# A change to a kernel

A Trainium2 kernel in raw Bass. Each change is traced through the code before it is run; then its result is given, and at the end why.

## The inputs

The reference program's inputs, by name, type and shape:

~~~text
x: float32 [64, 128, 256]
ctx_768: float32 [64, 128, 192]
L0_xattn_Wq: float32 [256, 1024]
L0_xattn_Wkv: float32 [192, 2048]
L0_xattn_Wproj: float32 [1024, 256]
L0_xattn_bproj: float32 [256]
L0_ffn_gate_w: float32 [8, 256]
L0_ffn_expert_w: float32 [8, 256, 256]
L0_ffn_expert_b: float32 [8, 256]
L0_ffn_combine_w: float32 [256, 256]
~~~

## The kernel

This version passes the check below.

~~~python
from contextlib import ExitStack
import concourse.bass as bass
from concourse import mybir
P = 128
F32 = mybir.dt.float32
F32R = mybir.dt.float32r
U32 = mybir.dt.uint32
ALU = mybir.AluOpType
ACT = mybir.ActivationFunctionType
AX_X = mybir.AxisListType.X
HALF = 64
HEAD_PAIRS = 8
SLOTS = HEAD_PAIRS
EPS = 1e-5
JOBS = [
    (0, "mid", "combine", 0, -3),
    (0, "late", "expert", 3, -2),
    (1, "mid", "value", 2, 0),
    (1, "late", "expert", 4, -2),
    (2, "mid", "value", 3, 0),
    (2, "late", "expert", 5, -2),
    (3, "mid", "turn_x1", 0, -1),
    (3, "late", "expert", 6, -2),
    (4, "mid", "gate", 0, -1),
    (4, "mid", "turn_x", 0, 1),
    (4, "late", "expert", 7, -2),
    (5, "mid", "turn_gate", 0, -1),
    (5, "mid", "value", 0, 1),
    (5, "late", "expert", 0, -1),
    (6, "mid", "value", 1, 1),
    (6, "late", "expert", 1, -1),
    (7, "mid", "turn_mixed", 0, -2),
    (7, "late", "expert", 2, -1),
]
BANKS = 3
PER_PAIR = {"expert": 8, "value": 4, "turn_x": 1, "turn_x1": 1, "gate": 1, "turn_gate": 1,
            "turn_mixed": 1, "combine": 1}
def plus(j, n):
    return j + n if n else j
def nth(j, per, k):
    return plus(j * per if per != 1 else j, k + 1)
def exists(j, pairs):
    return not isinstance(j, int) or 0 <= j < pairs
def wait(eng, sem, count):
    if not isinstance(count, int) or count > 0:
        eng.wait_ge(sem, count)
def steps(eng, pairs, step):
    for i in (-1, 0, 1, 2, 3):
        step(i, i % 2)
    with eng.Fori(4, pairs - 3, 2) as i:
        step(i, 0)
        step(i + 1, 1)
    for i in (pairs - 2, pairs - 1, pairs, pairs + 1, pairs + 2):
        step(i, i % 2)
def xattn_moe_kernel(nc, x, ctxT, wq, wkv, wkv_rest, wproj, bproj, gateT, expertT, expert_b, combineT, out):
    pairs = x.shape[0] // (2 * P)
    C = x.shape[1]
    D = wq.shape[1]
    E = gateT.shape[1]
    N2 = 2 * P
    x_pairs = x.rearrange("(j t p) c -> j p t c", t=2, p=P)
    out_pairs = out.rearrange("(j t p) c -> j p t c", t=2, p=P)
    with ExitStack() as stack:
        def sb(name, shape, dt=F32):
            return stack.enter_context(nc.sbuf_tensor(name, shape, dt))
        def sem(name):
            return stack.enter_context(nc.semaphore(name))
        def hilo(name, shape):
            return [sb(name + "_hi", shape, F32R), sb(name + "_lo", shape, F32R)]
        wq_s = hilo("wq_s", [P, 2, D])
        wkv0_s = hilo("wkv0_s", [P, 2 * D])
        wkvr_s = hilo("wkvr_s", [P, 2 * D])
        wproj_s = hilo("wproj_s", [P, HEAD_PAIRS, C])
        wexp_s = hilo("wexp_s", [P, 2, E * C])
        wcomb_s = hilo("wcomb_s", [P, 2, C])
        wgate = sb("wgate", [P, 2, P], F32R)
        gate_raw = sb("gate_raw", [P, 2, E])
        ebias = sb("ebias", [P, E * C])
        pbias = sb("pbias", [P, C])
        ident = sb("ident", [P, P])
        minus_half = sb("minus_half", [P, 2])
        eps = sb("eps", [P, 2])
        expert_no = sb("expert_no", [P, E])
        x_raw = sb("x_raw", [P, 2, C])
        c_raw = sb("c_raw", [P, 2, N2])
        xT = [hilo(f"xT{b}", [P, 2, N2]) for b in range(2)]
        cT = [(sb(f"cT{b}_hi", [P, 2, N2], F32R), sb(f"cT{b}_lo", [P, N2], F32R)) for b in range(2)]
        v_s = hilo("v_s", [P, 2, D])
        q_s = [hilo(f"q_s{b}", [P, N2]) for b in range(2)]
        k_s = [hilo(f"k_s{b}", [P, 2, N2]) for b in range(2)]
        probs = [sb(f"probs{b}", [P, 4, P]) for b in range(2)]
        pT_s = hilo("pT_s", [P, 4 * P])
        o_s = [hilo(f"o_s{b}", [P, 2, P]) for b in range(2)]
        later = sb("later", [P, 4, 2 * C])
        x1, xb, outb = (lambda y: (y[0:2], y[2], y[3]))([later[:, n, :].rearrange("p (t c) -> p t c", t=2)
                                                       for n in range(4)])
        x1T = [hilo(f"x1T{b}", [P, 2, N2]) for b in range(2)]
        mT_s = hilo("mT_s", [P, 2, N2])
        gate_s = sb("gate_s", [P, N2])
        scratch = sb("scratch", [P, 2, 2048])
        z = [scratch[:, 0, 0:512], scratch[:, 0, 512:1024]]
        th = [scratch[:, 0, 1024:1536], scratch[:, 0, 1536:2048]]
        acc = scratch[:, 1, 0:512]
        weighted = scratch[:, 1, 512:1024]
        mixed = scratch[:, 1, 1024:1536].rearrange("p (t c) -> p t c", t=2)
        xn2 = scratch[:, 1, 1536:2048].rearrange("p (t c) -> p t c", t=2)
        stats = [sb(f"stats{n}", [P, 2, 6]) for n in (1, 2)]
        mv = [sb(f"mv{n}", [P, 2, 2]) for n in (1, 2)]
        var_eps = [sb(f"var_eps{n}", [P, 2]) for n in (1, 2)]
        rstd = [sb(f"rstd{n}", [P, 2]) for n in (1, 2)]
        neg_max = [sb(f"neg_max{b}", [P, 4]) for b in range(2)]
        sums = [sb(f"sums{b}", [P, 4]) for b in range(2)]
        inv_sums = [sb(f"inv_sums{b}", [P, 4]) for b in range(2)]
        logits = sb("logits", [P, 2, E])
        top8 = sb("top8", [P, 2, 8])
        top_at = sb("top_at", [P, 2, 8], U32)
        top_atf = sb("top_atf", [P, 2, 2])
        neg_top = sb("neg_top", [P, 2])
        gate_exp = sb("gate_exp", [P, 2, 8])
        gate_sum = sb("gate_sum", [P, 2])
        gate_inv = sb("gate_inv", [P, 2])
        top_w = sb("top_w", [P, 2, 2])
        chosen = sb("chosen", [P, 4, E])
        route_w = [sb(f"route_w{b}", [P, 2, E]) for b in range(2)]
        qk_ps = stack.enter_context(nc.psum_tensor("qk_ps", [P, 512], F32))
        s_ps = stack.enter_context(nc.psum_tensor("s_ps", [P, 512], F32))
        pT_ps = stack.enter_context(nc.psum_tensor("pT_ps", [P, 512], F32))
        o_ps = stack.enter_context(nc.psum_tensor("o_ps", [P, 512], F32))
        proj_ps = stack.enter_context(nc.psum_tensor("proj_ps", [P, 512], F32))
        gen_ps = [stack.enter_context(nc.psum_tensor(f"gen_ps{b}", [P, 512], F32)) for b in range(BANKS)]
        x_in, c_in, xres_in, gate_in, bias_in, out_stored = (
            sem(n) for n in ("x_in", "c_in", "xres_in", "gate_in", "bias_in", "out_stored"))
        w_in = [sem(f"w_in{n}") for n in range(7)]
        const_a, const_b, zeroed = sem("const_a"), sem("const_b"), sem("zeroed")
        w_hi, w_lo_dve, w_lo_pool, gate_w_ready = (
            sem(n) for n in ("w_hi", "w_lo_dve", "w_lo_pool", "gate_w_ready"))
        qk_made, s_made, pT_made, o_made, proj_made = (
            sem(n) for n in ("qk_made", "s_made", "pT_made", "o_made", "proj_made"))
        made = {k: sem("made_" + k) for k in PER_PAIR}
        qk_hi, exp_done, pT_hi, o_hi, ctx_hi, tanh_done, tanh_plus, gate_exp_done = (
            sem(n) for n in ("qk_hi", "exp_done", "pT_hi", "o_hi", "ctx_hi", "tanh_done", "tanh_plus", "gate_exp_done"))
        hi_of = {k: sem("hi_" + k) for k in ("value", "turn_x", "turn_x1", "turn_mixed")}
        qk_lo, max_done, inv_done, pT_lo, o_lo, x1_done, xn_done, xn2_done, silu_done = (
            sem(n) for n in ("qk_lo", "max_done", "inv_done", "pT_lo", "o_lo", "x1_done", "xn_done",
                             "xn2_done", "silu_done"))
        drained = {k: sem("drained_" + k) for k in PER_PAIR}
        bn_done = [sem(f"bn_done{n}") for n in (1, 2)]
        mv_done = [sem(f"mv_done{n}") for n in (1, 2)]
        top_done, route_step, route_done = sem("top_done"), sem("route_step"), sem("route_done")
        ctx_rest = sem("ctx_rest")
        ctx_lo, probs_done, xb_done, mix_step, mix_done, mixed_done = (
            sem(n) for n in ("ctx_lo", "probs_done", "xb_done", "mix_step", "mix_done", "mixed_done"))
        eps_done = [sem(f"eps_done{n}") for n in (1, 2)]
        rstd_done = [sem(f"rstd_done{n}") for n in (1, 2)]
        block = stack.enter_context(nc.Block())
        def jobs(u, position, i):
            for n, (slot, pos, kind, k, off) in enumerate(JOBS):
                if slot == u and pos == position and exists(plus(i, off), pairs):
                    yield kind, k, plus(i, off), off, n % BANKS
        def bank_free(pe, i, n):
            m = n
            while True:
                m -= BANKS
                step_back = -(m // len(JOBS))
                _, _, kind, k, off = JOBS[m % len(JOBS)]
                j = plus(i, off - step_back)
                if exists(j, pairs):
                    pe.wait_ge(drained[kind], nth(j, PER_PAIR[kind], k))
                    return
                if isinstance(i, int) and i - step_back < -1:
                    return
        raw = [scratch[:, 0, :], scratch[:, 1, :], ebias[:, :], later[:, :, :].rearrange("p n c -> p (n c)"),
               scratch[:, 0, :], scratch[:, 1, :], later[:, 3, :]]
        WEIGHTS = [
            (wq.rearrange("(a p) n -> p a n", p=P), raw[0].rearrange("p (a n) -> p a n", a=2)),
            (wkv[0:P, :], raw[1]),
            (wkv_rest, raw[2]),
            (wproj.rearrange("(g p) n -> p g n", p=P), raw[3].rearrange("p (g n) -> p g n", g=HEAD_PAIRS)),
            (expertT[0:P, :], raw[4]),
            (expertT[P:2 * P, :], raw[5]),
            (combineT.rearrange("(a p) n -> p a n", p=P), raw[6].rearrange("p (a n) -> p a n", a=2)),
        ]
        flat = lambda ap, s: ap.rearrange(s)
        whole = slice(0, 2 * D)
        SPLIT = [
            (0, whole, *[flat(w[:, :, :], "p a n -> p (a n)") for w in wq_s]),
            (1, whole, *[w[:, :] for w in wkv0_s]),
            (2, whole, *[w[:, :] for w in wkvr_s]),
            (3, whole, *[flat(w[:, :, :], "p g n -> p (g n)") for w in wproj_s]),
        ]
        for a in range(2):
            for q in range(4):
                cols = slice(q * 512, (q + 1) * 512)
                SPLIT.append((4 + a, cols, *[w[:, a, cols] for w in wexp_s]))
        SPLIT.append((6, slice(0, 2 * C), *[flat(w[:, :, :], "p a n -> p (a n)") for w in wcomb_s]))
        BY_VECTOR, EXPERTS_SPLIT = 3, len(SPLIT) - 1
        QSCALE = float(HALF) ** -0.5
        def weight_hi(act, n):
            which, cols, hi, _ = SPLIT[n]
            act.wait_ge(w_in[which], 16)
            act.activation(hi, raw[which][:, cols], ACT.Copy, scale=QSCALE if n == 0 else 1.0).then_inc(w_hi, 1)
        def weight_lo(eng, n, done):
            eng.wait_ge(w_hi, n + 1)
            which, cols, hi, lo = SPLIT[n]
            if n == 0:
                eng.scalar_tensor_tensor(out=lo, in0=raw[0], scalar=QSCALE, in1=hi.bitcast(F32),
                                         op0=ALU.mult, op1=ALU.subtract).then_inc(done, 1)
            else:
                rows = HALF if n == 2 else P
                eng.tensor_tensor(lo[0:rows, :], raw[which][0:rows, cols], hi[0:rows, :].bitcast(F32),
                                  ALU.subtract).then_inc(done, 1)
        @block.sync
        def _(sp):
            def load_x(j):
                wait(sp, made["turn_x"], j)
                sp.dma_start(x_raw[:, :, :], x_pairs[j]).then_inc(x_in, 16)
            def load_ctx(j):
                wait(sp, ctx_hi, j)
                wait(sp, ctx_lo, j)
                wait(sp, ctx_rest, j)
                sp.dma_start(c_raw[:, :, :], ctxT[j].rearrange("p (a n) -> p a n", a=2)).then_inc(c_in, 16)
            def load_weights(n):
                if n in (4, 5):
                    sp.wait_ge(w_lo_dve, n - 3)
                elif n == 6:
                    sp.wait_ge(w_lo_pool, 1)
                of, to = WEIGHTS[n]
                sp.dma_start(to, of).then_inc(w_in[n], 16)
            load_x(0)
            load_ctx(0)
            for n in range(4):
                load_weights(n)
            sp.dma_start(gate_raw[:, :, :], gateT.rearrange("(a p) e -> p a e", p=P)).then_inc(gate_in, 16)
            sp.dma_start(pbias[:, :], bproj.partition_broadcast(P)).then_inc(bias_in, 16)
            load_weights(4)
            load_weights(5)
            sp.wait_ge(w_lo_dve, BY_VECTOR)
            sp.dma_start(ebias[:, :], expert_b.partition_broadcast(P)).then_inc(bias_in, 16)
            load_weights(6)
            def step(i, par):
                if exists(plus(i, -3), pairs):
                    sp.wait_ge(drained["combine"], i - 2)
                    sp.dma_start(out_pairs[i - 3], outb[:, :, :]).then_inc(out_stored, 16)
                if exists(i, pairs):
                    wait(sp, x1_done, i)
                    sp.dma_start(xb[:, :, :], x_pairs[i]).then_inc(xres_in, 16)
                if exists(i + 2, pairs):
                    load_ctx(i + 2)
                    load_x(i + 2)
            steps(sp, pairs, step)
            sp.wait_ge(out_stored, 16 * pairs)
        @block.tensor
        def _(pe):
            def products(out_ap, terms, start=True, stop=True, skip=False):
                for n, (l, r) in enumerate(terms):
                    mm = pe.matmul(out_ap, l, r, start=start and n == 0, stop=stop and n == len(terms) - 1,
                                   skip_group_check=skip)
                return mm
            def three(lhs, rhs, pick_l, pick_r):
                return [(pick_l(lhs[a]), pick_r(rhs[b])) for a, b in ((0, 0), (0, 1), (1, 0))]
            def queries_keys(j, p, par):
                if p == 0:
                    pe.wait_ge(drained["turn_x"], nth(j, 1, 0))
                if isinstance(j, int) and j == 0 and p == 0:
                    pe.wait_ge(w_hi, BY_VECTOR)
                    pe.wait_ge(w_lo_dve, BY_VECTOR)
                wait(pe, qk_lo, nth(j, HEAD_PAIRS, p - 1))
                cols = slice(p * P, (p + 1) * P)
                bank = qk_ps
                terms = []
                for a in range(2):
                    terms += three(wq_s, xT[par], lambda w: w[:, a, cols], lambda y: y[:, a, :])
                products(bank[:, 0:N2], terms)
                hi, lo = cT[par]
                products(bank[:, N2:2 * N2], [
                    (wkv0_s[0][:, cols], hi[:, 0, :]), (wkv0_s[0][:, cols], lo[:, :]), (wkv0_s[1][:, cols], hi[:, 0, :]),
                    (wkvr_s[0][:, cols], hi[:, 1, :]), (wkvr_s[1][:, cols], hi[:, 1, :]),
                ]).then_inc(qk_made, 1)
            def scores(j, p):
                pe.wait_ge(qk_lo, nth(j, HEAD_PAIRS, p))
                wait(pe, exp_done, nth(j, HEAD_PAIRS, p - 1))
                for t in range(2):
                    mm = products(s_ps[:, t * N2:(t + 1) * N2], three(
                        q_s[p % 2], k_s[p % 2], lambda q: q[:, t * P:(t + 1) * P], lambda k: k[:, t, :]))
                mm.then_inc(s_made, 1)
            def turn_probs(j, p):
                pe.wait_ge(probs_done, nth(j, HEAD_PAIRS, p))
                wait(pe, pT_lo, nth(j, HEAD_PAIRS, p - 1))
                for k in range(4):
                    mm = pe.transpose(pT_ps[:, k * P:(k + 1) * P], probs[p % 2][:, k, :], ident[:, :])
                mm.then_inc(pT_made, 1)
            def attend(j, p):
                pe.wait_ge(pT_lo, nth(j, HEAD_PAIRS, p))
                if p % 4 == 0:
                    pe.wait_ge(drained["value"], nth(j, 4, 2 * (p // 4) + 1))
                wait(pe, o_lo, nth(j, HEAD_PAIRS, p - 1))
                for t in range(2):
                    mm = products(o_ps[:, t * N2:(t + 1) * N2], three(
                        v_s, pT_s, lambda v: v[:, t, p * P:(p + 1) * P], lambda q: q[:, t * N2:(t + 1) * N2]))
                mm.then_inc(o_made, 1)
            def project(j, p):
                pe.wait_ge(o_lo, nth(j, HEAD_PAIRS, p))
                if p == 0:
                    wait(pe, x1_done, j)
                    if isinstance(j, int) and j == 0:
                        pe.wait_ge(w_lo_pool, 1)
                for t in range(2):
                    mm = products(proj_ps[:, t * C:(t + 1) * C], three(
                        o_s[p % 2], wproj_s, lambda o: o[:, t, :], lambda w: w[:, p, :]),
                        start=p == 0 and t == 0, stop=p == HEAD_PAIRS - 1, skip=True)
                mm.then_inc(proj_made, 1)
            def value(j, m, bank, par):
                c, t = m // 2, m % 2
                pe.wait_ge(ctx_lo, nth(j, 1, 0))
                pe.wait_ge(ctx_rest, nth(j, 1, 0))
                if isinstance(j, int) and j == 0 and m == 0:
                    pe.wait_ge(w_hi, BY_VECTOR)
                    pe.wait_ge(w_lo_dve, BY_VECTOR)
                hi, lo = cT[par]
                rows = slice(t * P, (t + 1) * P)
                cols = slice(D + c * 512, D + (c + 1) * 512)
                return products(bank[:, :], [
                    (hi[:, 0, rows], wkv0_s[0][:, cols]), (lo[:, rows], wkv0_s[0][:, cols]),
                    (hi[:, 0, rows], wkv0_s[1][:, cols]),
                    (hi[:, 1, rows], wkvr_s[0][:, cols]), (hi[:, 1, rows], wkvr_s[1][:, cols])])
            def turn(src, bank):
                for t in range(2):
                    for a in range(2):
                        mm = pe.transpose(bank[:, a * N2 + t * P:a * N2 + (t + 1) * P],
                                          src[:, t, a * P:(a + 1) * P], ident[:, :])
                return mm
            def gate(j, bank, par):
                pe.wait_ge(drained["turn_x1"], nth(j, 1, 0))
                if isinstance(j, int) and j == 0:
                    pe.wait_ge(gate_w_ready, 2)
                return products(bank[:, 0:N2], [(wgate[:, a, :], part[:, a, :]) for a in range(2) for part in x1T[par]])
            def turn_gate(j, bank):
                pe.wait_ge(drained["gate"], nth(j, 1, 0))
                for t in range(2):
                    mm = pe.transpose(bank[:, t * P:(t + 1) * P], gate_s[:, t * P:(t + 1) * P], ident[:, :])
                return mm
            def expert(j, k, bank, par):
                t, c = k // 4, k % 4
                if isinstance(j, int) and j == 0 and k == 0:
                    pe.wait_ge(w_lo_pool, EXPERTS_SPLIT - BY_VECTOR)
                terms = []
                for a in range(2):
                    terms += three(x1T[par], wexp_s, lambda y: y[:, a, t * P:(t + 1) * P],
                                   lambda w: w[:, a, c * 512:(c + 1) * 512])
                return products(bank[:, :], terms)
            def combine(j, bank):
                pe.wait_ge(drained["turn_mixed"], nth(j, 1, 0))
                if isinstance(j, int) and j == 0:
                    pe.wait_ge(w_lo_pool, len(SPLIT) - BY_VECTOR)
                for t in range(2):
                    terms = []
                    for a in range(2):
                        terms += three(mT_s, wcomb_s, lambda m: m[:, a, t * P:(t + 1) * P], lambda w: w[:, a, :])
                    mm = products(bank[:, t * C:(t + 1) * C], terms)
                return mm
            def general(i, u, position, par):
                for n, (slot, pos, kind, k, off) in enumerate(JOBS):
                    j = plus(i, off)
                    if slot != u or pos != position or not exists(j, pairs):
                        continue
                    bank_free(pe, i, n)
                    bank, jp = gen_ps[n % BANKS], (par + off) % 2
                    if kind == "expert":
                        mm = expert(j, k, bank, jp)
                    elif kind == "value":
                        mm = value(j, k, bank, jp)
                    elif kind == "turn_x":
                        pe.wait_ge(xn_done, nth(j, 1, 0))
                        mm = turn(x_raw, bank)
                    elif kind == "turn_x1":
                        pe.wait_ge(xn2_done, nth(j, 1, 0))
                        mm = turn(xn2, bank)
                    elif kind == "turn_mixed":
                        pe.wait_ge(mixed_done, nth(j, 2, 1))
                        mm = turn(mixed, bank)
                    elif kind == "gate":
                        mm = gate(j, bank, jp)
                    elif kind == "turn_gate":
                        mm = turn_gate(j, bank)
                    else:
                        mm = combine(j, bank)
                    mm.then_inc(made[kind], 1)
            pe.wait_ge(const_b, 1)
            def step(i, par):
                now, before, nxt = exists(i, pairs), exists(plus(i, -1), pairs), exists(i + 1, pairs)
                for u in range(SLOTS):
                    if now:
                        scores(i, u)
                    if u == 0 and before:
                        turn_probs(i - 1, 7)
                    if u > 0 and now:
                        turn_probs(i, u - 1)
                    if u < 6 and now:
                        queries_keys(i, u + 2, par)
                    if u >= 6 and nxt:
                        queries_keys(i + 1, u - 6, (par + 1) % 2)
                    general(i, u, "mid", par)
                    if u < 2 and before:
                        project(i - 1, 6 + u)
                    if u >= 2 and now:
                        project(i, u - 2)
                    if u == 0 and before:
                        attend(i - 1, 7)
                    if u > 0 and now:
                        attend(i, u - 1)
                    general(i, u, "late", par)
            steps(pe, pairs, step)
        def previous_expert(i, u):
            for slot, _, kind, k, off in JOBS:
                if kind == "expert" and slot == (u - 1) % SLOTS:
                    off -= u == 0
                    if exists(plus(i, off), pairs):
                        return k, plus(i, off), off
            return None
        @block.scalar
        def _(act):
            def split_hi(sem_in, count, pieces, done):
                act.wait_ge(sem_in, count)
                for to, of in pieces:
                    last = act.copy(to, of)
                last.then_inc(done, 1)
            def keys_values_ctx(j, par):
                act.wait_ge(c_in, (j + 1) * 16)
                wait(act, made["value"], nth(j, 4, 3 - 8))
                wait(act, qk_made, nth(j, HEAD_PAIRS, 7 - 16))
                act.copy(cT[par][0][:, :, :], c_raw[:, :, :]).then_inc(ctx_hi, 1)
            def exps(j, p):
                act.wait_ge(max_done, nth(j, HEAD_PAIRS, p))
                wait(act, pT_made, nth(j, HEAD_PAIRS, p - 2))
                wait(act, inv_done, nth(j, HEAD_PAIRS, p - 2))
                for k in range(4):
                    last = act.activation(probs[p % 2][:, k, :], s_ps[:, k * P:(k + 1) * P], ACT.Exp,
                                          bias=neg_max[p % 2][:, k:k + 1], accum_out=sums[p % 2][:, k:k + 1])
                last.then_inc(exp_done, 1)
            def qk(j, p):
                wait(act, s_made, nth(j, HEAD_PAIRS, p - 2))
                bank, kh = qk_ps, k_s[p % 2][0]
                split_hi(qk_made, nth(j, HEAD_PAIRS, p), [
                    (q_s[p % 2][0][:, :], bank[:, 0:N2]),
                    (kh[0:HALF, :, 0:P], bank[0:HALF, N2:].rearrange("p (t n) -> p t n", t=2)),
                    (kh[HALF:P, :, P:N2], bank[HALF:P, N2:].rearrange("p (t n) -> p t n", t=2))], qk_hi)
            def pT(j, p):
                wait(act, o_made, nth(j, HEAD_PAIRS, p - 1))
                split_hi(pT_made, nth(j, HEAD_PAIRS, p), [(pT_s[0][:, :], pT_ps[:, :])], pT_hi)
            def attended(j, p):
                wait(act, proj_made, nth(j, HEAD_PAIRS, p - 2))
                bank, oh = o_ps[:, :].rearrange("p (t n) -> p t n", t=2), o_s[p % 2][0]
                split_hi(o_made, nth(j, HEAD_PAIRS, p), [
                    (oh[0:HALF, :, :], bank[0:HALF, :, 0:P]), (oh[HALF:P, :, :], bank[HALF:P, :, P:N2])], o_hi)
            def tanh(j, k):
                act.wait_ge(drained["expert"], nth(j, 8, k))
                wait(act, mix_done, nth(j, 8, k - 2))
                act.activation(th[k % 2], z[k % 2], ACT.Tanh, scale=0.5).then_inc(tanh_done, 1)
            def tanh_plus_one(j, k):
                act.wait_ge(tanh_done, nth(j, 8, k))
                act.activation(th[k % 2], th[k % 2], ACT.Copy, bias=1.0).then_inc(tanh_plus, 1)
            def general(i, u, par):
                for kind, k, j, off, b in jobs(u, "mid", i):
                    bank, jp = gen_ps[b], (par + off) % 2
                    if kind == "value":
                        c, t = k // 2, k % 2
                        wait(act, o_made, nth(j, HEAD_PAIRS, 3 + 4 * c - 8))
                        split_hi(made[kind], nth(j, 4, k), [(v_s[0][:, t, c * 512:(c + 1) * 512], bank[:, :])], hi_of[kind])
                    elif kind in ("turn_x", "turn_x1", "turn_mixed"):
                        if kind == "turn_x":
                            to = xT[jp][0]
                            wait(act, qk_made, nth(j, HEAD_PAIRS, 7 - 16))
                        elif kind == "turn_x1":
                            to = x1T[jp][0]
                            wait(act, made["expert"], nth(j, 8, 7 - 16))
                        else:
                            to = mT_s[0]
                            wait(act, made["combine"], plus(j, 0))
                        split_hi(made[kind], nth(j, 1, 0), [(to[:, :, :].rearrange("p a n -> p (a n)"), bank[:, :])],
                                 hi_of[kind])
            def gate_exps(j):
                act.wait_ge(top_done, nth(j, 1, 0))
                for t in range(2):
                    last = act.activation(gate_exp[:, t, :], top8[:, t, :], ACT.Exp,
                                          bias=neg_top[:, t:t + 1], accum_out=gate_sum[:, t:t + 1])
                last.then_inc(gate_exp_done, 1)
            def step(i, par):
                now, before, nxt = exists(i, pairs), exists(plus(i, -1), pairs), exists(i + 1, pairs)
                for u in range(SLOTS):
                    if u == 0 and before:
                        pT(i - 1, 7)
                    if u > 0 and now:
                        pT(i, u - 1)
                    if now:
                        exps(i, u)
                    if u == 6 and before:
                        gate_exps(i - 1)
                    e = previous_expert(i, u)
                    if u == 3 and nxt:
                        keys_values_ctx(i + 1, (par + 1) % 2)
                    if u < 6 and now:
                        qk(i, u + 2)
                    if u >= 6 and nxt:
                        qk(i + 1, u - 6)
                    if e is not None:
                        tanh(e[1], e[0])
                    general(i, u, par)
                    if e is not None:
                        tanh_plus_one(e[1], e[0])
                    if u == 0 and before:
                        attended(i - 1, 7)
                    if u > 0 and now:
                        attended(i, u - 1)
                    if isinstance(i, int) and i == -1 and u in (0, 3, 4):
                        weight_hi(act, (0, 3, 4).index(u))
                    if isinstance(i, int) and i == -1 and u == 7:
                        weight_hi(act, 3)
                        act.wait_ge(gate_in, 16)
                        act.copy(wgate[:, :, 0:E], gate_raw[:, :, :]).then_inc(gate_w_ready, 1)
                    if isinstance(i, int) and i == 0:
                        weight_hi(act, 4 + u)
                    if isinstance(i, int) and i == 1 and u == 0:
                        weight_hi(act, EXPERTS_SPLIT)
            act.wait_ge(zeroed, 2)
            steps(act, pairs, step)
        @block.vector
        def _(dve):
            def split_lo(hi_sem, count, pieces, done):
                dve.wait_ge(hi_sem, count)
                for lo, of, hi in pieces:
                    last = dve.tensor_tensor(lo, of, hi.bitcast(F32), ALU.subtract)
                last.then_inc(done, 1)
            def norm_stats(j, n, src):
                for t in range(2):
                    dve.bn_stats(stats[n][:, t, :], src[:, t, :]).then_inc(bn_done[n], 1)
            def stats_ready(j, n):
                dve.wait_ge(bn_done[n], nth(j, 2, 1))
                wait(dve, (xn_done, xn2_done)[n], plus(j, 0))
            def norm_merge(j, n):
                for t in range(2):
                    dve.bn_aggr(mv[n][:, t, :], stats[n][:, t, :]).then_inc(mv_done[n], 1)
            def normalise(j, n, src, to, done):
                dve.wait_ge(rstd_done[n], nth(j, 1, 0))
                for t in range(2):
                    last = dve.tensor_scalar(to[:, t, :], src[:, t, :], mv[n][:, t, 0:1], rstd[n][:, t:t + 1],
                                             ALU.subtract, ALU.mult)
                last.then_inc(done, 1)
            def rest_lo(j, par):
                dve.wait_ge(ctx_hi, nth(j, 1, 0))
                rest = cT[par][0][HALF:P, 1, :]
                dve.tensor_tensor(rest, c_raw[HALF:P, 1, :], rest.bitcast(F32), ALU.subtract).then_inc(ctx_rest, 1)
            def row_max(j, p):
                dve.wait_ge(s_made, nth(j, HEAD_PAIRS, p))
                wait(dve, exp_done, nth(j, HEAD_PAIRS, p - 2))
                dve.tensor_reduce(neg_max[p % 2][:, :], s_ps[:, :].rearrange("p (k n) -> p k n", k=4), AX_X,
                                  ALU.max, negate=True).then_inc(max_done, 1)
            def inverse(j, p):
                dve.wait_ge(exp_done, nth(j, HEAD_PAIRS, p))
                wait(dve, probs_done, nth(j, HEAD_PAIRS, p - 2))
                dve.reciprocal(inv_sums[p % 2][:, :], sums[p % 2][:, :]).then_inc(inv_done, 1)
            def qk(j, p):
                bank, (kh, kl) = qk_ps, k_s[p % 2]
                split_lo(qk_hi, nth(j, HEAD_PAIRS, p), [
                    (q_s[p % 2][1][:, :], bank[:, 0:N2], q_s[p % 2][0][:, :]),
                    (kl[0:HALF, :, 0:P], bank[0:HALF, N2:].rearrange("p (t n) -> p t n", t=2), kh[0:HALF, :, 0:P]),
                    (kl[HALF:P, :, P:N2], bank[HALF:P, N2:].rearrange("p (t n) -> p t n", t=2), kh[HALF:P, :, P:N2])],
                    qk_lo)
            def pT(j, p):
                split_lo(pT_hi, nth(j, HEAD_PAIRS, p), [(pT_s[1][:, :], pT_ps[:, :], pT_s[0][:, :])], pT_lo)
            def attended(j, p):
                bank, (oh, ol) = o_ps[:, :].rearrange("p (t n) -> p t n", t=2), o_s[p % 2]
                split_lo(o_hi, nth(j, HEAD_PAIRS, p), [
                    (ol[0:HALF, :, :], bank[0:HALF, :, 0:P], oh[0:HALF, :, :]),
                    (ol[HALF:P, :, :], bank[HALF:P, :, P:N2], oh[HALF:P, :, :])], o_lo)
            def expert_bias(j, k, par):
                c = k % 4
                dve.wait_ge(made["expert"], nth(j, 8, k))
                if isinstance(j, int) and j == 0 and k == 0:
                    dve.wait_ge(w_hi, EXPERTS_SPLIT)
                    dve.wait_ge(w_lo_pool, EXPERTS_SPLIT - BY_VECTOR)
                    dve.wait_ge(bias_in, 32)
                wait(dve, silu_done, nth(j, 8, k - 2))
                b = expert_bank[k]
                dve.tensor_tensor(z[k % 2], gen_ps[b][:, :], ebias[:, c * 512:(c + 1) * 512],
                                  ALU.add).then_inc(drained["expert"], 1)
            expert_bank = {k: n % BANKS for n, (_, _, kind, k, _) in enumerate(JOBS) if kind == "expert"}
            def add_residual(j, par):
                dve.wait_ge(proj_made, nth(j, HEAD_PAIRS, 7))
                dve.wait_ge(xb_done, nth(j, 1, 0))
                flat_x1, flat_xb = (y[:, :, :].rearrange("p t c -> p (t c)") for y in (x1[par], xb))
                dve.tensor_tensor(flat_x1, proj_ps[:, :], flat_xb, ALU.add).then_inc(x1_done, 1)
            def gate_logits(j, bank):
                dve.wait_ge(made["turn_gate"], nth(j, 1, 0))
                parts = bank[:, 0:N2].rearrange("p (t n) -> p t n", t=2)[:, :, 0:2 * E]
                for t in range(2):
                    last = dve.tensor_reduce(logits[:, t, :], parts[:, t, :].rearrange("p (h e) -> p e h", h=2),
                                             AX_X, ALU.add)
                last.then_inc(drained["turn_gate"], 1)
            def logits_ready(j):
                dve.wait_ge(drained["turn_gate"], nth(j, 1, 0))
                wait(dve, gate_exp_done, plus(j, 0))
            def link(ins, j, n):
                ins.then_inc(route_step, 1)
                dve.wait_ge(route_step, nth(j, 6, n))
            def route_top(j):
                for t in range(2):
                    last = dve.max(top8[:, t, :], logits[:, t, :])
                link(last, j, 0)
                dve.tensor_scalar(neg_top[:, :], top8[:, :, 0], -1.0, None, ALU.mult).then_inc(top_done, 1)
                for t in range(2):
                    last = dve.max_index(top_at[:, t, :], top8[:, t, :], logits[:, t, :])
                link(last, j, 1)
                link(dve.tensor_copy(top_atf[:, :, :], top_at[:, :, 0:2]), j, 2)
                dve.tensor_tensor(chosen[:, :, :], expert_no[:, :].unsqueeze(1).broadcast_to([P, 4, E]),
                                  top_atf[:, :, :].rearrange("p t k -> p (t k)").unsqueeze(2).broadcast_to([P, 4, E]),
                                  ALU.is_equal)
            def route_weights(j, par):
                dve.wait_ge(gate_exp_done, nth(j, 1, 0))
                link(dve.reciprocal(gate_inv[:, :], gate_sum[:, :]), j, 3)
                link(dve.scalar_tensor_tensor(out=top_w[:, :, :], in0=gate_exp[:, :, 0:2], scalar=0.5,
                                              in1=gate_inv[:, :].unsqueeze(2).broadcast_to([P, 2, 2]),
                                              op0=ALU.mult, op1=ALU.mult), j, 4)
                link(dve.tensor_tensor(chosen[:, :, :], chosen[:, :, :],
                                       top_w[:, :, :].rearrange("p t k -> p (t k)").unsqueeze(2).broadcast_to([P, 4, E]),
                                       ALU.mult), j, 5)
                wait(dve, mix_done, nth(j, 8, 7 - 16))
                both = chosen[:, :, :].rearrange("p (t k) e -> p t k e", k=2)
                dve.tensor_tensor(route_w[par][:, :, :], both[:, :, 0, :], both[:, :, 1, :],
                                  ALU.add).then_inc(route_done, 1)
            def general(i, u, par):
                for kind, k, j, off, b in jobs(u, "mid", i):
                    bank, jp = gen_ps[b], (par + off) % 2
                    if kind == "value":
                        c, t = k // 2, k % 2
                        cols = slice(c * 512, (c + 1) * 512)
                        split_lo(hi_of[kind], nth(j, 4, k), [(v_s[1][:, t, cols], bank[:, :], v_s[0][:, t, cols])],
                                 drained[kind])
                    elif kind in ("turn_x", "turn_x1", "turn_mixed"):
                        hi, lo = {"turn_x": xT[jp], "turn_x1": x1T[jp], "turn_mixed": mT_s}[kind]
                        flat2 = "p a n -> p (a n)"
                        split_lo(hi_of[kind], nth(j, 1, 0), [
                            (lo[:, :, :].rearrange(flat2), bank[:, :], hi[:, :, :].rearrange(flat2))], drained[kind])
                    elif kind == "gate":
                        dve.wait_ge(made[kind], nth(j, 1, 0))
                        wait(dve, made["turn_gate"], plus(j, 0))
                        dve.tensor_copy(gate_s[:, :], bank[:, 0:N2]).then_inc(drained[kind], 1)
                    elif kind == "turn_gate":
                        gate_logits(j, bank)
                    elif kind == "combine":
                        dve.wait_ge(made[kind], nth(j, 1, 0))
                        wait(dve, out_stored, j * 16)
                        dve.tensor_tensor(outb[:, :, :].rearrange("p t c -> p (t c)"), bank[:, :],
                                          x1[jp][:, :, :].rearrange("p t c -> p (t c)"),
                                          ALU.add).then_inc(drained[kind], 1)
            def step(i, par):
                now, before, nxt = exists(i, pairs), exists(plus(i, -1), pairs), exists(i + 1, pairs)
                nxtp = (par + 1) % 2
                for u in range(SLOTS):
                    e = previous_expert(i, u)
                    if now:
                        row_max(i, u)
                    if u == 6 and before:
                        logits_ready(i - 1)
                    if u == 3 and before:
                        wait(dve, made["turn_x1"], i - 1)
                        normalise(i - 1, 1, x1[nxtp], xn2, xn2_done)
                    if u < 2 and before:
                        attended(i - 1, 6 + u)
                    if u >= 2 and now:
                        attended(i, u - 2)
                    if u == 2 and before:
                        add_residual(i - 1, nxtp)
                    if u == 6 and before:
                        route_top(i - 1)
                    if u == 0 and before:
                        pT(i - 1, 7)
                    if u > 0 and now:
                        pT(i, u - 1)
                    if e is not None:
                        expert_bias(e[1], e[0], (par + e[2]) % 2)
                    if u == 0 and nxt:
                        dve.wait_ge(x_in, (i + 2) * 16)
                        norm_stats(i + 1, 0, x_raw)
                    if u == 2 and before:
                        dve.wait_ge(x1_done, nth(i - 1, 1, 0))
                        norm_stats(i - 1, 1, x1[nxtp])
                    if u == 0 and nxt:
                        stats_ready(i + 1, 0)
                    if u == 2 and before:
                        stats_ready(i - 1, 1)
                    if u == 4 and nxt:
                        rest_lo(i + 1, nxtp)
                    if now:
                        inverse(i, u)
                    if u == 3 and nxt:
                        normalise(i + 1, 0, x_raw, x_raw, xn_done)
                    if u == 0 and nxt:
                        norm_merge(i + 1, 0)
                    if u == 2 and before:
                        norm_merge(i - 1, 1)
                    if u < 6 and now:
                        qk(i, u + 2)
                    if u >= 6 and nxt:
                        qk(i + 1, u - 6)
                    if u == 6 and before:
                        route_weights(i - 1, nxtp)
                    general(i, u, par)
                    if isinstance(i, int) and i == -1 and u in (0, 3, 4):
                        weight_lo(dve, (0, 3, 4).index(u), w_lo_dve)
                    if isinstance(i, int) and i == 0 and u == 2:
                        dve.wait_ge(gate_w_ready, 1)
                        dve.tensor_tensor(wgate[:, :, E:2 * E], gate_raw[:, :, :], wgate[:, :, 0:E].bitcast(F32),
                                          ALU.subtract).then_inc(gate_w_ready, 1)
            for e in range(E):
                last = dve.memset(expert_no[:, e:e + 1], float(e))
            last.then_inc(const_a, 1)
            dve.memset(wkvr_s[1][HALF:P, :].bitcast(F32), 0.0)
            dve.wait_ge(const_a, 1)
            steps(dve, pairs, step)
        @block.gpsimd
        def _(pool):
            def split_ctx_lo(j, par):
                pool.wait_ge(ctx_hi, nth(j, 1, 0))
                hi, lo = cT[par]
                pool.tensor_tensor(lo[:, :], c_raw[:, 0, :], hi[:, 0, :].bitcast(F32),
                                   ALU.subtract).then_inc(ctx_lo, 1)
            def rsqrt(j, n):
                pool.wait_ge(mv_done[n], nth(j, 2, 1))
                wait(pool, rstd_done[n], plus(j, 0))
                pool.tensor_tensor(var_eps[n][:, :], mv[n][:, :, 1], eps[:, :], ALU.add).then_inc(eps_done[n], 1)
                pool.wait_ge(eps_done[n], nth(j, 1, 0))
                pool.tensor_tensor(rstd[n][:, :], var_eps[n][:, :], minus_half[:, :], ALU.pow).then_inc(rstd_done[n], 1)
            def normalise_probs(j, p):
                pool.wait_ge(inv_done, nth(j, HEAD_PAIRS, p))
                b = p % 2
                pool.tensor_tensor(probs[b][:, :, :], probs[b][:, :, :],
                                   inv_sums[b][:, :].unsqueeze(2).broadcast_to([P, 4, P]),
                                   ALU.mult).then_inc(probs_done, 1)
            def silu(j, k):
                pool.wait_ge(tanh_plus, nth(j, 8, k))
                pool.tensor_tensor(th[k % 2], th[k % 2], z[k % 2], ALU.mult).then_inc(silu_done, 1)
            def mix(j, k, par):
                t, c = k // 4, k % 4
                pool.wait_ge(silu_done, nth(j, 8, k))
                pool.wait_ge(route_done, nth(j, 1, 0))
                src = th[k % 2].rearrange("p (e c) -> p e c", e=2)
                w = route_w[par][:, t, 2 * c:2 * c + 2].unsqueeze(2).broadcast_to([P, 2, C])
                if c == 0:
                    wait(pool, mixed_done, nth(j, 2, t - 1))
                    pool.tensor_tensor(acc.rearrange("p (e c) -> p e c", e=2), src, w, ALU.mult).then_inc(mix_done, 1)
                    return
                adds = 6 * 1
                wait(pool, mix_step, nth(j, adds, 3 * t + c - 2))
                pool.tensor_tensor(weighted.rearrange("p (e c) -> p e c", e=2), src, w, ALU.mult).then_inc(mix_done, 1)
                pool.wait_ge(mix_done, nth(j, 8, k))
                pool.tensor_tensor(acc, acc, weighted, ALU.add).then_inc(mix_step, 1)
                if c == 3:
                    pool.wait_ge(mix_step, nth(j, adds, 3 * t + 2))
                    wait(pool, made["turn_mixed"], plus(j, 0))
                    pool.tensor_tensor(mixed[:, t, :], acc[:, 0:C], acc[:, C:2 * C], ALU.add).then_inc(mixed_done, 1)
            def add_proj_bias(j):
                if isinstance(j, int) and j == 0:
                    pool.wait_ge(bias_in, 32)
                pool.wait_ge(xres_in, (j + 1) * 16)
                for t in range(2):
                    last = pool.tensor_tensor(xb[:, t, :], xb[:, t, :], pbias[:, :], ALU.add)
                last.then_inc(xb_done, 1)
            def step(i, par):
                now, before, nxt = exists(i, pairs), exists(plus(i, -1), pairs), exists(i + 1, pairs)
                nxtp = (par + 1) % 2
                for u in range(SLOTS):
                    if u == 1 and nxt:
                        rsqrt(i + 1, 0)
                    if now:
                        normalise_probs(i, u)
                    if u == 2 and before:
                        rsqrt(i - 1, 1)
                    if (e := previous_expert(i, u)) is not None:
                        silu(e[1], e[0])
                        mix(e[1], e[0], (par + e[2]) % 2)
                    if u == 3 and nxt:
                        split_ctx_lo(i + 1, nxtp)
                    if u == 5 and now:
                        add_proj_bias(i)
                    if isinstance(i, int) and i == -1 and u == 7:
                        weight_lo(pool, 3, w_lo_pool)
                    if isinstance(i, int) and i == 0:
                        weight_lo(pool, 4 + u, w_lo_pool)
                    if isinstance(i, int) and i == 1 and u == 0:
                        weight_lo(pool, EXPERTS_SPLIT, w_lo_pool)
            for b in range(2):
                for part in k_s[b]:
                    pool.memset(part[:, :, :].bitcast(F32), 0.0)
            pool.memset(wgate[:, :, :].bitcast(F32), 0.0)
            pool.memset(eps[:, :], EPS)
            pool.memset(minus_half[:, :], -0.5).then_inc(zeroed, 2)
            pool.memset(ident[:, :], 0.0).then_inc(const_b, 1)
            pool.wait_ge(const_b, 1)
            pool.affine_select(out=ident[:, :], in_=ident[:, :], compare_op=ALU.not_equal, fill=1.0, base=0,
                               pattern=[[-1, P]], channel_multiplier=1).then_inc(const_b, 1)
            steps(pool, pairs, step)
def kernel(x, ctx_768, L0_xattn_Wq, L0_xattn_Wkv, L0_xattn_Wproj, L0_xattn_bproj, L0_ffn_gate_w,
           L0_ffn_expert_w, L0_ffn_expert_b, L0_ffn_combine_w):
    import numpy as np
    import concourse.bacc as bacc
    from concourse.bass_utils import run_bass_kernel_spmd
    x, ctx, wkv = np.asarray(x), np.asarray(ctx_768), np.asarray(L0_xattn_Wkv)
    B, S, C = x.shape
    K = ctx.shape[2]
    ctx_pairs = ctx.reshape(B // 2, 2 * S, K).transpose(0, 2, 1)
    rest = ctx_pairs[:, 128:, :]
    ctxT = np.concatenate([ctx_pairs[:, :128, :], np.concatenate([rest, rest], axis=1)], axis=2)
    arrays = {
        "x": x.reshape(B * S, C),
        "ctxT": ctxT,
        "wq": np.asarray(L0_xattn_Wq),
        "wkv": wkv,
        "wkv_rest": np.concatenate([wkv[128:], wkv[128:]], axis=0),
        "wproj": np.asarray(L0_xattn_Wproj),
        "bproj": np.asarray(L0_xattn_bproj),
        "gateT": np.asarray(L0_ffn_gate_w).T,
        "expertT": np.asarray(L0_ffn_expert_w).transpose(2, 0, 1).reshape(C, -1),
        "expert_b": np.asarray(L0_ffn_expert_b).reshape(-1),
        "combineT": np.asarray(L0_ffn_combine_w).T,
    }
    arrays = {f"in_{k}": np.ascontiguousarray(v) for k, v in arrays.items()}
    nc = bacc.Bacc("TRN2", target_bir_lowering=False, num_devices=1)
    args = [nc.dram_tensor(k, v.shape, mybir.dt.from_np(v.dtype), kind="ExternalInput").ap() for k, v in arrays.items()]
    args.append(nc.dram_tensor("out_dram", (B * S, C), F32, kind="ExternalOutput").ap())
    xattn_moe_kernel(nc, *args)
    got = run_bass_kernel_spmd(nc, [arrays], core_ids=[0]).results[0]["out_dram"]
    return got.reshape(B, S, C)
~~~

## The check

Each version is built for the chip and then run in the instruction-level simulator with its race detector on. The run must end, and the outputs must be finite and agree with the reference within bounds. A version can fail by a data race, a semaphore race, a deadlock, NaN or inf, wrong values, a read of memory that it has not written, or a refusal by the build. The simulator fills memory that was never written with NaN and refuses most reads of bytes that still belong to an earlier tile.

## Change 1, to the kernel above

~~~diff
--- before.py
+++ after.py
@@ -236,7 +236,6 @@
             load_weights(5)
             sp.wait_ge(w_lo_dve, BY_VECTOR)
             sp.dma_start(ebias[:, :], expert_b.partition_broadcast(P)).then_inc(bias_in, 16)
-            load_weights(6)
             def step(i, par):
                 if exists(plus(i, -3), pairs):
                     sp.wait_ge(drained["combine"], i - 2)
@@ -247,6 +246,8 @@
                 if exists(i + 2, pairs):
                     load_ctx(i + 2)
                     load_x(i + 2)
+                if isinstance(i, int) and i == 0:
+                    load_weights(6)
             steps(sp, pairs, step)
             sp.wait_ge(out_stored, 16 * pairs)
         @block.tensor
@@ -511,10 +512,9 @@
                         attended(i - 1, 7)
                     if u > 0 and now:
                         attended(i, u - 1)
-                    if isinstance(i, int) and i == -1 and u in (0, 3, 4):
-                        weight_hi(act, (0, 3, 4).index(u))
-                    if isinstance(i, int) and i == -1 and u == 7:
-                        weight_hi(act, 3)
+                    if isinstance(i, int) and i == -1 and u == 4:
+                        for n in range(BY_VECTOR + 1):
+                            weight_hi(act, n)
                         act.wait_ge(gate_in, 16)
                         act.copy(wgate[:, :, 0:E], gate_raw[:, :, :]).then_inc(gate_w_ready, 1)
                     if isinstance(i, int) and i == 0:
@@ -522,6 +522,7 @@
                     if isinstance(i, int) and i == 1 and u == 0:
                         weight_hi(act, EXPERTS_SPLIT)
             act.wait_ge(zeroed, 2)
+            act.activation(neg_top[:, :], minus_half[:, :], ACT.Exp)
             steps(act, pairs, step)
         @block.vector
         def _(dve):
@@ -705,8 +706,9 @@
                     if u == 6 and before:
                         route_weights(i - 1, nxtp)
                     general(i, u, par)
-                    if isinstance(i, int) and i == -1 and u in (0, 3, 4):
-                        weight_lo(dve, (0, 3, 4).index(u), w_lo_dve)
+                    if isinstance(i, int) and i == -1 and u == 4:
+                        for n in range(BY_VECTOR):
+                            weight_lo(dve, n, w_lo_dve)
                     if isinstance(i, int) and i == 0 and u == 2:
                         dve.wait_ge(gate_w_ready, 1)
                         dve.tensor_tensor(wgate[:, :, E:2 * E], gate_raw[:, :, :], wgate[:, :, 0:E].bitcast(F32),
@@ -782,7 +784,7 @@
                         split_ctx_lo(i + 1, nxtp)
                     if u == 5 and now:
                         add_proj_bias(i)
-                    if isinstance(i, int) and i == -1 and u == 7:
+                    if isinstance(i, int) and i == -1 and u == 4:
                         weight_lo(pool, 3, w_lo_pool)
                     if isinstance(i, int) and i == 0:
                         weight_lo(pool, 4 + u, w_lo_pool)
~~~

### Trace

1. The diff, hunk by hunk.
 - SP preamble: `load_weights(6)` goes. It carried `sp.wait_ge(w_lo_pool, 1)` and the DMA of combineT into `raw[6]` = `later[:, 3, :]`, with `w_in[6]`.
 - SP `step`: the same call reappears at the end of step 0, after `load_ctx(2)` and `load_x(2)`.
 - ACT, i = -1: `weight_hi` 0, 1, 2, formerly at u = 0, 3, 4, and `weight_hi(3)` with the `wgate` copy, formerly at u = 7, are all at u = 4. Semaphores are `w_hi` and `gate_w_ready`.
 - ACT preamble: a new Exp reads `minus_half` and writes `neg_top`, with no increment.
 - DVE, i = -1: `weight_lo` 0, 1, 2 are all at u = 4 (`w_lo_dve`).
 - Pool, i = -1: `weight_lo(pool, 3, ...)` moves from u = 7 to u = 4 (`w_lo_pool`).

2. The new Exp. Operands are fp32 [P, 2] tiles in SBUF, legal for ACT. `minus_half` is written by the Pool memset whose own `.then_inc(zeroed, 2)` meets `act.wait_ge(zeroed, 2)`. The result is exp(-0.5) = 0.61, finite. The next writer of `neg_top` is DVE in `route_top(0)` at i = 1, u = 6. By then DVE has waited on ACT completions such as `exp_done` and `qk_hi`. The Trainium skill states that ScalarE is a strict FIFO, and those increments come from instructions long after the Exp. That pair is ordered.

3. Can the grouped splits deadlock at i = -1? SP issues weights 0 to 3 and `gate_raw` before its first wait on `w_lo_dve`, so `w_in[0..3]` and `gate_in` reach 16 without help. ACT at u = 4 first does `general`, the turn_x high part of pair 0. It needs `made["turn_x"]` 1, from PE, which needs `xn_done` 1. DVE gives that at u = 3 after the Pool `rsqrt` at u = 1. None of these waits on a weight. ACT then takes `w_hi` to 4. DVE runs its three with `w_hi` 1, 2, 3, taking `w_lo_dve` to 3, and Pool passes `w_hi` >= 4. PE's first `queries_keys(0, 0)` at u = 6 wants `w_hi` 3 and `w_lo_dve` 3, both reachable. No cycle here.

4. Do the grouped splits still match the reuse of `scratch`? `load_weights(4)` waits `w_lo_dve` >= 1, `load_weights(5)` >= 2, and `ebias` >= 3. Each low part waited for its high part through `w_hi`, so both readers of `raw[0]`, `raw[1]`, `raw[2]` are finished before the overwrite. These orders stay whole.

5. The removed block in SP. Which later SP instructions relied on its wait `w_lo_pool` >= 1? `raw[3]` is `later[:, :, :]` flattened, 4 x 512 = 2048 columns, the raw wproj. Its parts are `x1` = columns 0 to 1023, `xb` = 1024 to 1535, `outb` = 1536 to 2047. Its readers are `weight_hi(act, 3)` and `weight_lo(pool, 3, w_lo_pool)`. The latter gives the first `w_lo_pool` increment, so in the old order nothing SP did in `steps` could precede the end of both readers.

6. SP by hand now. After the `ebias` DMA comes step -1: `exists(-4)` is false, `exists(-1)` is false, `exists(1)` is true. `load_ctx(1)` waits `ctx_hi` 1, `ctx_lo` 1, `ctx_rest` 1; `load_x(1)` waits `made["turn_x"]` 1. Step 0: `exists(-3)` is false; `exists(0)` is true. `wait(sp, x1_done, 0)` emits nothing because the count is 0. Then `sp.dma_start(xb[:, :, :], x_pairs[0])` writes `later[:, 2, :]`. Only afterwards comes `load_weights(6)` with `w_lo_pool` >= 1.

7. Does some other wait of SP imply that `raw[3]` is free? `ctx_hi` 1 comes from ACT at u = 3, before the split group at u = 4. `ctx_lo` 1 comes from Pool at u = 3, before `weight_lo(pool, 3, ...)` at u = 4. `ctx_rest` 1 comes from DVE at u = 4 before its group and needs only `ctx_hi`. `made["turn_x"]` 1 needs only `xn_done`, `const_b` and predecessors. The strongest is `w_lo_dve` >= 3, which implies `w_hi` >= 3: splits 0, 1, 2. ACT's split 3 follows that third increment, and `w_hi` 4 and `w_lo_pool` 1 are implied by none of them.

8. So three accesses conflict with the `xb` DMA with no order: the Pool subtract that reads all of `raw[3]`, ACT's copy that reads it, and the wproj DMA that writes it. For the last, only ACT waits on `w_in[3]`, and SP learns nothing of it. Both DMAs come from the SP queue, but the Trainium skill states that DMAs through one engine or queue are not ordered and only the completion semaphore orders them.

9. Is the overlap real, or only formal? SP is released by DVE's third low part. At about that time ACT runs split 3 over 2048 columns, near 1.9 us at 0.83 ns per element, and Pool's two-input subtract follows at about 4.5 us for 2048 fp32. The small loads of context 1, x 1 and `xb` issue in that window, with about 2 us of fixed DMA cost each. The `xb` write can well land before Pool has read columns 1024 to 1535. wproj's low part would also be damaged, but the unordered pair stands on any timing.

10. The other users of `later`. `x1[0]` is written by `add_residual(0)` after `proj_made` 8, and `project(0, 0)` waits `w_lo_pool` >= 1, so it is covered. `add_proj_bias(0)` comes after Pool's split 3 and waits `xres_in` 16. combineT into `later[:, 3, :]` keeps its own `w_lo_pool` wait.

11. Does the later `load_weights(6)` hang? SP passes `load_ctx(2)` with `ctx_hi` 2 (ACT, i = 0, u = 3) and `load_x(2)` with `made["turn_x"]` 2 (PE, i = 0, slot 4). ACT needs `w_in[6]` only at i = 1, u = 0, so the load is issued without depending on it. `outb` is first written by combine(0) at i = 3, whose PE wait is `w_lo_pool` 10, i.e. 13 - 3, after both readers of `raw[6]`.

12. Weighing. Steps 2, 3, 4, 10 and 11 close. Steps 5 to 9 leave the step-0 `xb` DMA unordered with the wproj DMA and with both readers of `raw[3]`, on every schedule, early in the run. Wrong values could follow, but the detector should meet the race first. The forecast is a data race on `later[:, 2, :]`.

Verdict before the run: it fails with a data race (chance of passing: 4 in 100).

### Result

The version failed with a data race.

~~~text
RaceCondition: Single-core race (core 0)
WRITE(later) without proper synchronization with prior op READ(later) which is Pool instruction #18, but this WRITE is only synchronized with Pool instructions through #17. The current op is SDMA packets on HWDGE queue of SP (qSPDynamicHW) engines 0,1,2,3,4,5,6,7,8,9,10,11,12,13,14,15 (#13 on engine 0).
Prior Instruction I-7843 :  PL TensorTensor wait:S[w_hi]>=4 out=[dt.float32r@wproj_s_lo_set:[[2048, 128], [1, 2048]]] in=[dt.float32@later_set:[[2048, 128], [1, 2048]], dt.float32@wproj_s_hi_set:[[2048, 128], [1, 2048]]] op=AluOpType.subtract  update:S[w_lo_pool]++1
Current Instruction I-72 :  SP DMACopy out=[dt.float32@later_set+1024:[[2048, 128], [256, 2], [1, 256]]] in=[dt.float32@in_x_set:[[256, 128], [32768, 2], [1, 256]]] queue=qSPDynamicHW mode=Copy oob_is_err=True cce_op=AluOpType.bypass single_packet=False ant_dge_precooked=True  update:S[xres_in]+=16
~~~

## Trying a fix

Steps 5 to 8 found this fault. Prior `I-7843`, Pool `#18`, is split 3's subtract over 2048 columns; current `I-72` is step 0's `xb` DMA at `later_set+1024`, SDMA `#13`. SP needs `w_lo_pool` 1 before that DMA; the bound `#17` stops just short.

~~~diff
--- before.py
+++ after.py
@@ -242,4 +242,6 @@
                     sp.dma_start(out_pairs[i - 3], outb[:, :, :]).then_inc(out_stored, 16)
                 if exists(i, pairs):
+                    if isinstance(i, int) and i == 0:
+                        sp.wait_ge(w_lo_pool, 1)
                     wait(sp, x1_done, i)
                     sp.dma_start(xb[:, :, :], x_pairs[i]).then_inc(xres_in, 16)
~~~

The first `w_lo_pool` increment follows Pool's subtract, which waited `w_hi` 4, which ACT gave after `w_in[3]` 16: both readers and the wproj DMA precede `xb`. Pool reaches it at i = -1 without needing SP's step 0, so no cycle forms. Later increments follow the counted one on Pool. `load_weights(6)` stays late. The remaining risk is a hidden second fault, perhaps around the new Exp; none shows in the orders retraced. Chance of passing: 92 in 100.

The patched version passed the check.

The pass confirms that `sp.wait_ge(w_lo_pool, 1)` before the first `xb` DMA cures the race in the simulator; the patched version was not run on a chip. It keeps the change: context 1 and x 1 load ahead of the wait, and combineT stays late. Step 0's `xb` load waits for the split of wproj again, as it did before the change. The wait inside `load_weights(6)` is now already met when reached.

## Why change 1 failed

A DMA may overwrite a staging tile only after the load into it has landed and every engine that reads it has finished, and the engine that issues the DMA must learn this through semaphores or explicit drains, directly or by way of other engines. The Trainium skill has engines synchronize only through semaphores. Before the change, the `w_lo_pool` wait in `load_weights(6)`, ahead of `steps`, protected every `xb` load.

A chip is exposed: x could replace raw wproj columns before Pool subtracts, giving a wrong low part. This was not run on a chip.

The trace in hindsight. The forecast was right. Steps 5 to 7 decided it: the removed wait, the empty `x1_done` wait at count 0, and the list showing that no other SP wait covers split 3. Recounted: `len(SPLIT)` is 4 + 8 + 1 = 13, and 13 - 3 = 10.

The message settles the Pool pair. The unordered ACT read and wproj DMA write of step 8 follow from the code but are not named by it; the same repair wait orders both. The overlap estimate in step 9 was not tested. The pass of the patched version supports the closings on the Exp, the grouped splits and the late combineT load under the simulator.

To carry over. When an instruction that carries a wait is moved later in its engine's program, list every access that leaned on that wait and now comes before it, check whether its own wait vanishes at count 0 on the first trip, and look for staging aliases such as raw wproj over `xb`.
